# Re-interleaving the per-trip software pipeline of the two-layer graph kernel on Pool, ScalarE, VectorE and TensorE, with the `onex2` write split into its own step

A Trainium2 kernel in raw Bass, reviewed for correctness before it was run.

## The reference

~~~python
import numpy as np
import jax
import jax.numpy as jnp
def _softmax(x, axis=-1):
    return jax.nn.softmax(x, axis=axis)
def _gelu(x):
    return jax.nn.gelu(x, approximate=True)
def _silu(x):
    return jax.nn.silu(x)
def _sigmoid(x):
    return jax.nn.sigmoid(x)
def _layernorm(x, axis=-1, eps=1e-05):
    m = jnp.mean(x, axis=axis, keepdims=True)
    v = jnp.var(x, axis=axis, keepdims=True)
    return (x - m) / jnp.sqrt(v + eps)
def _scatter_add(tgt, idx, src, axis=0):
    return tgt.at[idx].add(src)
def _segment_sum(src, seg, n):
    return jax.ops.segment_sum(src, seg, n)
kernel_name = 'mk_adj_resnorm_d2_adj_r2_992918'
def setup_inputs(seed: int=0):
    np.random.seed(seed)
    _w = jnp.asarray
    def _rec_inputs():
        import jax
        import jax.numpy as jnp
        _gk = jax.random.key(seed)
        x = -6.813e-05 + 0.02003 * jax.random.normal(jax.random.fold_in(_gk, 1), (64, 128, 128), jnp.float32)
        _w = (1.0 + jnp.arange(128, dtype=jnp.float32)) ** (-0.5)
        _w = _w / _w.mean()
        _pij = jnp.clip(0.03125 * _w[:, None] * _w[None, :], 0.0, 1.0)
        _a = jax.random.uniform(jax.random.fold_in(_gk, 2), (64, 128, 128)) < _pij
        _af = _a.astype(jnp.float32)
        adj = _af
        return (x, adj)
    x, adj = _rec_inputs()
    def _L0_gnn_setup():
        import jax, jax.numpy as jnp
        import numpy as np
        C = 1.0
        MIN_NORM = 1e-15
        EPS = 1e-07
        def _sqnorm(x):
            return jnp.sum(x * x, axis=-1, keepdims=True)
        def _norm(x):
            return jnp.sqrt(jnp.maximum(_sqnorm(x), MIN_NORM))
        def _atanh(u):
            return jnp.arctanh(jnp.clip(u, -1.0 + EPS, 1.0 - EPS))
        def mobius_add(x, y, c):
            x2 = _sqnorm(x)
            y2 = _sqnorm(y)
            xy = jnp.sum(x * y, axis=-1, keepdims=True)
            num = (1.0 + 2.0 * c * xy + c * y2) * x + (1.0 - c * x2) * y
            den = 1.0 + 2.0 * c * xy + c * c * x2 * y2
            return num / jnp.maximum(den, MIN_NORM)
        def logmap0(p, c):
            sc = jnp.sqrt(c)
            pn = _norm(p)
            return p / pn / sc * _atanh(sc * pn)
        def logmap(p1, p2, c):
            sub = mobius_add(-p1, p2, c)
            sn = _norm(sub)
            lam = 2.0 / jnp.maximum(1.0 - c * _sqnorm(p1), MIN_NORM)
            sc = jnp.sqrt(c)
            return 2.0 / sc / lam * _atanh(sc * sn) * sub / sn
        def expmap(p, u, c):
            un = _norm(u)
            lam = 2.0 / jnp.maximum(1.0 - c * _sqnorm(p), MIN_NORM)
            sc = jnp.sqrt(c)
            second = jnp.tanh(sc * lam * un / 2.0) * u / (sc * un)
            return mobius_add(p, second, c)
        key = jax.random.key(seed)
        k1, k2, k3 = jax.random.split(key, 3)
        B, N, D = (1, 512, 128)
        x = jax.random.normal(k1, (B, N, D), jnp.float32) * 0.02
        adj = (jax.random.uniform(k2, (B, N, N)) < 0.05).astype(jnp.float32)
        att_w = jax.random.normal(k3, (2 * D,), jnp.float32) * 0.1
        att_b = jnp.zeros((), jnp.float32)
        return {'x': x, 'adj': adj, 'att_w': att_w, 'att_b': att_b}
    _L0_gnn_all = _L0_gnn_setup()
    _L0_gnn_in = {k: v for k, v in _L0_gnn_all.items() if k in ('att_w', 'att_b')}
    del _L0_gnn_all
    def _L1_gnn_setup():
        import jax, jax.numpy as jnp
        import numpy as np
        B, S, H, HID = (1, 512, 128, 128)
        LN_EPS = 1e-05
        def _layernorm(y, gamma, beta):
            mu = jnp.mean(y, axis=-1, keepdims=True)
            var = jnp.mean(jnp.square(y - mu), axis=-1, keepdims=True)
            return (y - mu) * jax.lax.rsqrt(var + LN_EPS) * gamma + beta
        key = jax.random.key(seed)
        ks = jax.random.split(key, 8)
        x = jax.random.normal(ks[0], (B, S, H), dtype=jnp.float32)
        adj = jax.random.uniform(ks[1], (B, S, S), dtype=jnp.float32)
        W1 = jax.random.normal(ks[2], (2 * H, HID), dtype=jnp.float32) / np.sqrt(2 * H)
        b1 = jnp.zeros((HID,), dtype=jnp.float32)
        W2 = jax.random.normal(ks[3], (HID, HID), dtype=jnp.float32) / np.sqrt(HID)
        b2 = jnp.zeros((HID,), dtype=jnp.float32)
        gamma = jnp.ones((HID,), dtype=jnp.float32)
        beta = jnp.zeros((HID,), dtype=jnp.float32)
        return {'x': x, 'adj': adj, 'W1': W1, 'b1': b1, 'W2': W2, 'b2': b2, 'gamma': gamma, 'beta': beta}
    _L1_gnn_all = _L1_gnn_setup()
    _L1_gnn_in = {k: v for k, v in _L1_gnn_all.items() if k in ('W1', 'b1', 'W2', 'b2', 'gamma', 'beta')}
    del _L1_gnn_all
    return {'x': x, 'adj': adj, 'L0_gnn_att_w': _L0_gnn_in['att_w'], 'L0_gnn_att_b': _L0_gnn_in['att_b'], 'L1_gnn_W1': _L1_gnn_in['W1'], 'L1_gnn_b1': _L1_gnn_in['b1'], 'L1_gnn_W2': _L1_gnn_in['W2'], 'L1_gnn_b2': _L1_gnn_in['b2'], 'L1_gnn_gamma': _L1_gnn_in['gamma'], 'L1_gnn_beta': _L1_gnn_in['beta']}
def reference(x, adj, L0_gnn_att_w, L0_gnn_att_b, L1_gnn_W1, L1_gnn_b1, L1_gnn_W2, L1_gnn_b2, L1_gnn_gamma, L1_gnn_beta):
    import jax
    import jax.numpy as jnp
    def _L0_gnn_ref(x, adj, att_w, att_b):
        import jax, jax.numpy as jnp
        import numpy as np
        C = 1.0
        MIN_NORM = 1e-15
        EPS = 1e-07
        def _sqnorm(x):
            return jnp.sum(x * x, axis=-1, keepdims=True)
        def _norm(x):
            return jnp.sqrt(jnp.maximum(_sqnorm(x), MIN_NORM))
        def _atanh(u):
            return jnp.arctanh(jnp.clip(u, -1.0 + EPS, 1.0 - EPS))
        def mobius_add(x, y, c):
            x2 = _sqnorm(x)
            y2 = _sqnorm(y)
            xy = jnp.sum(x * y, axis=-1, keepdims=True)
            num = (1.0 + 2.0 * c * xy + c * y2) * x + (1.0 - c * x2) * y
            den = 1.0 + 2.0 * c * xy + c * c * x2 * y2
            return num / jnp.maximum(den, MIN_NORM)
        def logmap0(p, c):
            sc = jnp.sqrt(c)
            pn = _norm(p)
            return p / pn / sc * _atanh(sc * pn)
        def logmap(p1, p2, c):
            sub = mobius_add(-p1, p2, c)
            sn = _norm(sub)
            lam = 2.0 / jnp.maximum(1.0 - c * _sqnorm(p1), MIN_NORM)
            sc = jnp.sqrt(c)
            return 2.0 / sc / lam * _atanh(sc * sn) * sub / sn
        def expmap(p, u, c):
            un = _norm(u)
            lam = 2.0 / jnp.maximum(1.0 - c * _sqnorm(p), MIN_NORM)
            sc = jnp.sqrt(c)
            second = jnp.tanh(sc * lam * un / 2.0) * u / (sc * un)
            return mobius_add(p, second, c)
        B, N, D = x.shape
        x_t = logmap0(x, C)
        left = x_t @ att_w[:D]
        right = x_t @ att_w[D:]
        att = jax.nn.sigmoid(left[:, :, None] + right[:, None, :] + att_b) * adj
        x_local = logmap(x[:, :, None, :], x[:, None, :, :], C)
        support_t = jnp.einsum('bij,bijd->bid', att, x_local)
        return expmap(x, support_t, C)
    def _L1_gnn_ref(x, adj, W1, b1, W2, b2, gamma, beta):
        import jax, jax.numpy as jnp
        import numpy as np
        B, S, H, HID = (1, 512, 128, 128)
        LN_EPS = 1e-05
        def _layernorm(y, gamma, beta):
            mu = jnp.mean(y, axis=-1, keepdims=True)
            var = jnp.mean(jnp.square(y - mu), axis=-1, keepdims=True)
            return (y - mu) * jax.lax.rsqrt(var + LN_EPS) * gamma + beta
        hi = jnp.einsum('bsh,hk->bsk', x, W1[:H])
        hj = jnp.einsum('bsh,hk->bsk', x, W1[H:])
        h = jax.nn.relu(hi[:, :, None, :] + hj[:, None, :, :] + b1)
        y = jnp.einsum('bijk,kl->bijl', h, W2) + b2
        y = _layernorm(y, gamma, beta)
        out = jnp.einsum('bij,bijh->bih', adj, y)
        return out
    x = _layernorm(x + _L0_gnn_ref(x, adj, L0_gnn_att_w, L0_gnn_att_b), axis=-1)
    x = _layernorm(x + _L1_gnn_ref(x, adj, L1_gnn_W1, L1_gnn_b1, L1_gnn_W2, L1_gnn_b2, L1_gnn_gamma, L1_gnn_beta), axis=-1)
    return x
_drawn_inputs = setup_inputs
def setup_inputs(seed=0):
    import zlib
    import numpy as np
    out = dict(_drawn_inputs(seed))
    spreads = {'L1_gnn_b1': (0.0, 0.1),
     'L1_gnn_b2': (0.0, 0.1),
     'L1_gnn_gamma': (1.0, 0.2),
     'L1_gnn_beta': (0.0, 0.1)}
    factors = {'L0_gnn_att_w': 3.809}
    for name, (base, spread) in spreads.items():
        noise = np.random.default_rng([zlib.crc32(name.encode()), seed]).standard_normal(out[name].shape)
        drawn = base * np.exp(spread * noise) if base else spread * noise
        out[name] = jnp.asarray(drawn.astype(out[name].dtype))
    for name, factor in factors.items():
        out[name] = (out[name] * factor).astype(out[name].dtype)
    return out
~~~

## The kernel before

This version passed the check below.

Parts that the change does not touch are left out, as marked.

~~~python
from contextlib import ExitStack
import concourse.bass as bass
from concourse import mybir
NB = 64
N = 128
D = 128
GB = 4
NG = NB // GB
W = GB * N
CH = 4
T = CH * 128
TILES = GB + 1
CAP = T + 128
PARTS = 3
ROWS = 4 * GB
X2, BB, LL, RR = range(4)
MIN_NORM = 1e-15
CLIP = 1.0 - 1e-7
LN_EPS = 1e-5
LOG_MIN_NORM = -34.538776394910684
ROW_STEPS, COL_STEPS, DENSE_ROW_STEPS = 28, 14, 8
UQ_STEP, DE_STEP = 13, 21
TINY = 2.0 ** -60
SIG_MAX = 1e19
ALU = mybir.AluOpType
ACT = mybir.ActivationFunctionType
# ... lines 27 to 30 left out
AX_X = mybir.AxisListType.X
GROUP_STEPS = """loaded adj_loaded adjt_loaded xt_loaded xm2 lr sqx x2 x2m lpn pn pcl at1 at2 xcol lrc rowsb rowst_ps rowst d2 bj_ps
lg bjs esig esigc lse den nm denc lnn lnd ls lsc uu ucl l1 l2 qe q2e w0 dl w1 wt mm sw xmp sqm sws uqm lun un zz ez
ga tx hh bns bna vare lv rs x1s x1a x1t_ps x1t scan degs dega off offc mid rank vt bsq bdiff bad
held bc bm rbm rpn xmr mmr run th dec rd newton
fin1 fin2 fin3 fbns fbna fvare flv frs fout stored rows frows cols""".split()
BATCH_STEPS = "tab t0 r1 t1 t2b absd si vg ie ies sj hps ht yps z ss lnv rstd sit ops osb".split()
ONCE_STEPS = "const selb w2sum w2c b2c ones badr nall okn flagf flag".split()
DENSE_STEPS = "loaded x1 x1t_ps x1t hps hidden_ready h y z sq lv r w o turned rows bns var lv2 rs out stored".split()
def two_graph_layers(nc, x_n, x_t, adj_n, adj_t, att_w, att_b, W1, b1, W2, b2, gamma, beta,
                     c_f32, c_fp16, c_sel, out, groups=NG):
    with ExitStack() as ctx:
        def sb(name, shape, dt=F32):
            return ctx.enter_context(nc.sbuf_tensor(name, shape, dt))
        sem = {n: ctx.enter_context(nc.semaphore(f"s_{n}"))
# ... lines 46 to 92 left out
        tiny = sb("tiny", [128, 80 * GB])
        tiny_names = """x2 bc bm hbm be rbm hx2 hbc hbm_ hbm2 hbe hrbm x2m lpn pn pcl at1 at2 rpn dat fac0 fac lcol
        xmr mmr c1 m1 m2 al ax bx xu t2 t3 t4 t5 t6 uq uqm lun un zz ez e1 re th run rho r2 s1 rxu tw0 tw nx de dec
        rd rr gg ga2 ga0 ga t7 t8 t9 vare lv rs ra rb rsn dg""".split()
        c = {n: tiny[:, GB * k:GB * (k + 1)] for k, n in enumerate(tiny_names)}
        fresh, held = tiny[:, 0:6 * GB], tiny[:, 6 * GB:12 * GB]
        h = dict(x2=c["hx2"], bc=c["hbc"], bm=c["hbm_"], hbm=c["hbm2"], be=c["hbe"], rbm=c["hrbm"])
        half_c = sb("half_c", [128, GB])
        vals = sb("vals", [128, ROWS])
        vv = vals[:, :].rearrange("p (b t) -> p t b", t=4)
# ... lines 103 to 146 left out
        banks = [ctx.enter_context(nc.psum_tensor(f"bank{k}", [128, 512], F32)) for k in range(8)]
# ... lines 148 to 168 left out
        class Chain:
            def __init__(self, eng, sem_, steps):
                self.eng, self.sem, self.steps = eng, sem_, steps
            def start(self, g):
                self.base, self.k = g * self.steps, 0
            def __call__(self, ins, wait=True):
                self.k += 1
                ins.then_inc(self.sem, 1)
                if wait:
                    self.eng.wait_ge(self.sem, self.base + self.k)
            def end(self):
# ... lines 180 to 254 left out
        def _(pool):
            tt = nc.gpsimd.tensor_tensor
            ones_c = ones_f[:, 0:GB]
            cols, rows = Chain(pool, sem["cols"], COL_STEPS), Chain(pool, sem["rows"], ROW_STEPS)
            def badness(g):
                pool.wait_ge(sem["adj_loaded"], 16 * g + 16)
# ... lines 261 to 291 left out
                tt(wt[:, :], w1[:, :], w0[:, :], ALU.mult).then_inc(sem["wt"], 1)
            def hold(g):
                if not first(g):
                    pool.wait_ge(sem["ga"], g)
                pool.wait_ge(sem["rbm"], g + 1)
                pool.wait_ge(sem["cols"], COL_STEPS * g + COL_STEPS)
                pool.wait_ge(sem["bm"], g + 1)
                if not first(g):
                    pool.wait_ge(sem["zz"], g)
                tt(held, fresh, ones_f[:, 0:6 * GB], ALU.mult).then_inc(sem["held"], 1)
            def cols_1(g):
                cols.start(g)
                pool.wait_ge(sem["x2"], g + 1)
                pool.wait_ge(sem["bc"], g + 1)
                pool.wait_ge(sem["const"], 16 * 11)
                pool.wait_ge(sem["ones"], 2)
                if not first(g):
                    pool.wait_ge(sem["held"], g)
                cols(tt(vv[:, BB, :], c["bc"], ones_c, ALU.mult), wait=False)
                cols(tt(vv[:, X2, :], c["x2"], ones_c, ALU.mult), wait=False)
                if not first(g):
                    pool.wait_ge(sem["sw"], g)
                tt(onex2[:, 1:2 * GB:2], c["x2"], ones_c, ALU.mult).then_inc(sem["xcol"], 1)
                pool.wait_ge(sem["bm"], g + 1)
                cols(tt(c["hbm"], c["bm"], half_c[:, :], ALU.mult))
                cols(tt(c["be"], c["hbm"], c["bc"], ALU.mult), wait=False)
            def cols_2(g):
                pool.wait_ge(sem["at1"], g + 1)
                pool.wait_ge(sem["at2"], g + 1)
                cols(tt(c["dat"], c["at1"], c["at2"], ALU.subtract))
                pool.wait_ge(sem["rpn"], g + 1)
                cols(tt(c["fac0"], c["dat"], c["rpn"], ALU.mult))
                cols(tt(c["fac"], c["fac0"], half_c[:, :], ALU.mult))
                pool.wait_ge(sem["lrc"], g + 1)
                cols(tt(vv[:, RR, :], lrs[:, 1:2 * GB:2], c["fac"], ALU.mult), wait=False)
                cols(tt(c["lcol"], lrs[:, 0:2 * GB:2], c["fac"], ALU.mult))
                cols(tt(vv[:, LL, :], c["lcol"], attb[:, :].to_broadcast([128, GB]), ALU.add))
            def split_rows(g):
                if not first(g):
                    pool.wait_ge(sem["rowst_ps"], g)
                ones_r = ones_f[:, 0:ROWS]
                cols(tt(rowsb[:, 0:ROWS], vals[:, :], ones_r, ALU.mult))
                cols(tt(q1[:, :], vals[:, :], rowsb[:, 0:ROWS], ALU.subtract))
                cols(tt(rowsb[:, ROWS:2 * ROWS], q1[:, :], ones_r, ALU.mult))
                cols(tt(q2[:, :], q1[:, :], rowsb[:, ROWS:2 * ROWS], ALU.subtract))
                tt(rowsb[:, 2 * ROWS:3 * ROWS], q2[:, :], ones_r, ALU.mult).then_inc(sem["rowsb"], 1)
                pool.wait_ge(sem["rowsb"], g + 1)
                cols.end()
            def rows_1(g):
                rows.start(g)
                pool.wait_ge(sem["held"], g + 1)
                pool.wait_ge(sem["sws"], g + 1)
                rows(tt(c["c1"], sws[:, 0:2 * GB:2], sws[:, 1:2 * GB:2], ALU.add))
                rows(tt(c["m1"], h["hbm"], c["c1"], ALU.mult), wait=False)
                pool.wait_ge(sem["xmr"], g + 1)
                rows(tt(c["bx"], h["be"], c["xmr"], ALU.mult), wait=False)
                rows(tt(c["m2"], h["bm"], c["xmr"], ALU.mult))
                rows(tt(c["al"], c["m2"], c["m1"], ALU.subtract))
                rows(tt(c["ax"], c["al"], h["x2"], ALU.mult))
                rows(tt(c["xu"], c["ax"], c["bx"], ALU.add))
                rows(tt(c["t2"], c["al"], c["xu"], ALU.mult), wait=False)
                rows(tt(c["t3"], c["al"], c["xmr"], ALU.mult), wait=False)
                pool.wait_ge(sem["mmr"], g + 1)
                rows(tt(c["t4"], h["be"], c["mmr"], ALU.mult))
                rows(tt(c["t5"], c["t3"], c["t4"], ALU.add))
                rows(tt(c["t6"], h["be"], c["t5"], ALU.mult))
                rows(tt(c["uq"], c["t2"], c["t6"], ALU.add))
            def rows_2(g):
                pool.wait_ge(sem["un"], g + 1)
                tt(c["zz"], c["un"], h["rbm"], ALU.mult).then_inc(sem["zz"], 1)
            def rows_3(g):
                pool.wait_ge(sem["run"], g + 1)
                pool.wait_ge(sem["th"], 3 * g + 3)
                rows(tt(c["rho"], c["th"], c["run"], ALU.mult))
                rows(tt(c["rxu"], c["rho"], c["xu"], ALU.mult), wait=False)
                rows(tt(c["r2"], c["rho"], c["rho"], ALU.mult))
                rows(tt(c["tw0"], c["rxu"], c["rxu"], ALU.add), wait=False)
                rows(tt(c["s1"], c["r2"], c["uqm"], ALU.mult))
                rows(tt(c["tw"], c["tw0"], ones_c, ALU.add), wait=False)
                rows(tt(c["t7"], h["x2"], c["s1"], ALU.mult))
                rows(tt(c["de"], c["t7"], c["tw"], ALU.add), wait=False)
                rows(tt(c["nx"], c["tw"], c["s1"], ALU.add))
            def rows_4(g):
                rows(tt(c["gg"], c["rho"], h["bc"], ALU.mult), wait=False)
                pool.wait_ge(sem["rd"], g + 1)
                rows(tt(c["t9"], c["rd"], c["nx"], ALU.mult))
                rows(tt(c["rr"], c["gg"], c["rd"], ALU.mult))
                rows(tt(c["t8"], c["rr"], c["al"], ALU.mult), wait=False)
                rows(tt(c["ga2"], c["rr"], h["be"], ALU.mult))
                rows(tt(c["ga0"], c["t8"], c["t9"], ALU.add))
                tt(c["ga"], c["ga0"], ones_c, ALU.add).then_inc(sem["ga"], 1)
# ... lines 383 to 396 left out
                    pool.wait_ge(sem["fbns"], g)
                    pool.wait_ge(sem["fout"], g)
                pool.wait_ge(sem["dega"], 2 * g + 2)
                pool.wait_ge(sem["const"], 16 * 11)
                tt(wide(fin1[:, :]), beb[:, :].unsqueeze(1).to_broadcast([128, GB, 128]),
                   spread(bt(deg_all, g, GB)), ALU.mult).then_inc(sem["fin1"], 1)
                pool.wait_ge(sem["fin1"], g + 1)
                pool.wait_ge(sem["e_osb"], GB * g + GB)
                tt(fin1[:, :], fin1[:, :], osb[:, :], ALU.add).then_inc(sem["fin2"], 1)
                settle(pool)
                pool.wait_ge(sem["fin2"], g + 1)
                pool.wait_ge(sem["x1a"], g + 1)
                tt(fin1[:, :], fin1[:, :], grp(x1_all, g), ALU.add).then_inc(sem["fin3"], 1)
            def body(a, b, e, f):
                if b is not None:
                    hold(b)
                if a is not None:
                    cols_1(a)
                    cols_2(a)
                    split_rows(a)
                if b is not None:
                    rows_1(b)
                    rows_2(b)
                    rows_3(b)
                    rows_4(b)
                    h_part(b)
                if a is not None:
                    rank_edges(a)
                    badness(a)
                    weights(a)
                if b is not None:
                    keep_x1(b)
                if e is not None:
                    finish(e)
            run_groups(pool, body)
        @block.scalar
        def _(act):
            fn = nc.scalar.activation
            nc.scalar.preload_act_table_set("natural_log_exp_and_others")
            act.wait_ge(sem["const"], 16 * 11)
            act.wait_ge(sem["ones"], 1)
# ... lines 438 to 440 left out
            def l0_x(g):
# ... lines 442 to 447 left out
                if not first(g):
                    act.wait_ge(sem["x2"], g)
                fn(sqx[:, :], grp(x_all, g), ACT.Square).then_inc(sem["sqx"], 1)
            def l0_norm(g):
# ... lines 452 to 495 left out
            def l0_w0(g):
# ... lines 497 to 499 left out
                fn(w0[:, :], q2e[:, :], ACT.Exp, scale=-1.0).then_inc(sem["w0"], 1)
            def l0_m(g):
                act.wait_ge(sem["sw"], g + 1)
                if not first(g):
# ... lines 504 to 508 left out
                fn(sqm[:, :], m_ps, ACT.Square).then_inc(sem["sqm"], 1)
            def l0_un(g):
                act.wait_ge(sem["uqm"], g + 1)
                fn(c["lun"], c["uqm"], ACT.Ln).then_inc(sem["lun"], 1)
# ... lines 513 to 555 left out
            def relu(g, k):
# ... lines 557 to 560 left out
                fn(ht[:, :], h_ps, ACT.Relu, bias=b1c[:, :]).then_inc(sem["e_ht"], 1)
            def keep_y(g, k):
                q, s = TILES * g + k, slot(k)
                act.wait_ge(sem["e_yps"], q + 1)
# ... lines 565 to 572 left out
                last.then_inc(sem["e_ss"], 1)
            def inv_std(g, k):
                q, s = TILES * g + k, slot(k)
                act.wait_ge(sem["e_ss"], q + 1)
# ... lines 577 to 580 left out
                fn(rstd[:, s, :], lnv[:, s, :], ACT.Exp, scale=-0.5).then_inc(sem["e_rstd"], 1)
            def finish(g):
                act.wait_ge(sem["fvare"], g + 1)
                fn(f["lv"], f["vare"], ACT.Ln).then_inc(sem["flv"], 1)
                act.wait_ge(sem["flv"], g + 1)
                fn(f["rs"], f["lv"], ACT.Exp, scale=-0.5).then_inc(sem["frs"], 1)
            def store(g):
                act.wait_ge(sem["fout"], g + 1)
                act.dma_start(grp(out, g), fo[:, :]).then_inc(sem["stored"], 16)
            def body(a, b, e, f):
                if a is not None:
                    l0_x(a)
                if e is not None:
                    relu(e, 0)
                if a is not None:
                    l0_norm(a)
                if e is not None:
                    distance(e, 2)
                if a is not None:
                    l0_atanh(a)
                if e is not None:
                    keep_y(e, 0)
                    inv_std(e, 0)
                if b is not None:
                    l0_m(b)
                if e is not None:
                    relu(e, 1)
                if a is not None:
                    l0_rows(a)
                if e is not None:
                    distance(e, 3)
                    keep_y(e, 1)
                    inv_std(e, 1)
                if b is not None:
                    l0_un(b)
                if a is not None:
                    l0_bc(a)
                if e is not None:
                    relu(e, 2)
                if b is not None:
                    l0_ez(b)
                if e is not None:
                    distance(e, 4)
                if a is not None:
                    l0_esig(a)
                if e is not None:
                    keep_y(e, 2)
                    inv_std(e, 2)
                if f is not None:
                    finish(f)
                if a is not None:
                    l0_lse(a)
                if e is not None:
                    relu(e, 3)
                if a is not None:
                    l0_logs(a)
                if e is not None:
                    keep_y(e, 3)
                    inv_std(e, 3)
                if b is not None:
                    l0_rs(b)
                if f is not None:
                    store(f)
                if a is not None:
                    l0_u(a)
                if e is not None:
                    relu(e, 4)
                if b is not None:
                    l0_x1t(b)
                if a is not None:
                    l0_at(a)
                if e is not None:
                    keep_y(e, 4)
                    inv_std(e, 4)
                if b is not None:
                    split0(b, 0)
                    distance(b, 0)
                    split1(b, 0)
                if a is not None:
                    l0_w0(a)
                if b is not None:
                    split0(b, 1)
                    distance(b, 1)
                    split1(b, 1)
                if a is not None:
                    bad(a)
            run_groups(act, body)
            act.wait_ge(sem["stored"], 16 * groups)
            def dense():
                with act.Fori(0, NB) as b:
                    act.wait_ge(sem["dense_loaded"], 32 * b + 32)
                    fn(g_x1, bt(x1_all, b), ACT.Copy).then_inc(sem["dense_x1"], 1)
                    act.wait_ge(sem["dense_x1t_ps"], b + 1)
                    fn(g_x1t, lg_ps[:, 0:128], ACT.Copy).then_inc(sem["dense_x1t"], 1)
# ... lines 675 to 694 left out
        def _(dve):
            v = nc.vector
            tt, ts, stt = v.tensor_tensor, v.tensor_scalar, v.scalar_tensor_tensor
            v.memset(one1[:, :], 1.0).then_inc(sem["ones"], 1)
            v.memset(half_c[:, :], 0.5)
            v.memset(eps1[:, :], LN_EPS)
            v.memset(rowsb[:, :], 0.0)
# ... lines 702 to 712 left out
            dve.wait_ge(sem["b2c"], 2)
            ts(b2c[:, :], b2b[:, :], b2s[:, :], None, ALU.add).then_inc(sem["b2c"], 1)
            dve.wait_ge(sem["b2c"], 3)
            v.memset(onesb[:, :], 1.0)
            setup = Chain(dve, sem["b2c"], 7)
            setup.base, setup.k = 3, 0
            setup(ts(b2p[:, 0, :], b2c[:, :], 1.0, None, ALU.mult))
            setup(tt(b2r[:, :], b2c[:, :], b2p[:, 0, :], ALU.subtract))
            setup(ts(b2p[:, 1, :], b2r[:, :], 1.0, None, ALU.mult))
            setup(tt(b2p[:, 2, :], b2r[:, :], b2p[:, 1, :], ALU.subtract))
            setup(ts(b2k[:, :], b2p[:, 0, :], ident[:, 0:1], None, ALU.mult))
            for n in range(1, PARTS):
                setup(stt(b2k[:, :], b2p[:, n, :], ident[:, n:n + 1], b2k[:, :], ALU.mult, ALU.add))
            setup.end()
            rows, frows = Chain(dve, sem["newton"], 3), Chain(dve, sem["frows"], 3)
            def x_sq(g):
                dve.wait_ge(sem["sqx"], g + 1)
                if not first(g):
                    dve.wait_ge(sem["held"], g)
                    dve.wait_ge(sem["cols"], COL_STEPS * g)
                v.tensor_reduce(c["x2"], wide(sqx[:, :]), AX_X, ALU.add).then_inc(sem["x2"], 1)
                dve.wait_ge(sem["x2"], g + 1)
                ts(c["x2m"], c["x2"], MIN_NORM, None, ALU.max).then_inc(sem["x2m"], 1)
                ts(c["bc"], c["x2"], -1.0, 1.0, ALU.mult, ALU.add).then_inc(sem["bc"], 1)
                dve.wait_ge(sem["bc"], g + 1)
                if not first(g):
                    dve.wait_ge(sem["rbm"], g)
                ts(c["bm"], c["bc"], MIN_NORM, None, ALU.max).then_inc(sem["bm"], 1)
            def reciprocals(g):
                dve.wait_ge(sem["bm"], g + 1)
                v.reciprocal(c["rbm"], c["bm"]).then_inc(sem["rbm"], 1)
                dve.wait_ge(sem["pn"], g + 1)
                ts(c["pcl"], c["pn"], CLIP, None, ALU.min).then_inc(sem["pcl"], 1)
                v.reciprocal(c["rpn"], c["pn"]).then_inc(sem["rpn"], 1)
            def keep_lr(g):
                dve.wait_ge(sem["lr"], g + 1)
                if not first(g):
                    dve.wait_ge(sem["cols"], COL_STEPS * g)
                ts(lrs[:, :], lr_ps, 1.0, None, ALU.mult).then_inc(sem["lrc"], 1)
            def clip_esig(g):
                dve.wait_ge(sem["esig"], g + 1)
                ts(esig[:, :], esig[:, :], SIG_MAX, None, ALU.min).then_inc(sem["esigc"], 1)
            def pairs_a(g):
                dve.wait_ge(sem["d2"], g + 1)
                if not first(g):
# ... lines 758 to 761 left out
                for u in range(GB):
                    last = stt(den[:, cut(u)], bjs[:, cut(u)], c["bc"][:, u:u + 1], d2_ps[:, cut(u)], ALU.mult, ALU.add)
                last.then_inc(sem["den"], 1)
                dve.wait_ge(sem["den"], g + 1)
                ts(den[:, :], den[:, :], MIN_NORM, None, ALU.max).then_inc(sem["denc"], 1)
            def pairs_b(g):
                dve.wait_ge(sem["lnn"], g + 1)
                dve.wait_ge(sem["lnd"], g + 1)
# ... lines 770 to 775 left out
                stt(qe[:, :], ls[:, :], 0.5, lnd[:, :], ALU.mult, ALU.add).then_inc(sem["qe"], 1)
            def clip_u(g):
                dve.wait_ge(sem["uu"], g + 1)
                if not first(g):
# ... lines 780 to 782 left out
            def dot_x(g):
# ... lines 784 to 788 left out
                v.tensor_reduce(c["xmr"], wide(xmp[:, :]), AX_X, ALU.add).then_inc(sem["xmr"], 1)
            def dot_m(g):
                dve.wait_ge(sem["sqm"], g + 1)
                v.tensor_reduce(c["mmr"], wide(sqm[:, :]), AX_X, ALU.add).then_inc(sem["mmr"], 1)
# ... lines 793 to 795 left out
            def recip_un(g):
                dve.wait_ge(sem["un"], g + 1)
                v.reciprocal(c["run"], c["un"]).then_inc(sem["run"], 1)
            def tanh(g):
                dve.wait_ge(sem["ez"], g + 1)
                ts(c["e1"], c["ez"], 1.0, None, ALU.add).then_inc(sem["th"], 1)
# ... lines 802 to 855 left out
            def ranks_b(g):
# ... lines 857 to 863 left out
                tt(bt(mid_all, g, GB), offc[:, :], bt(half_all, g, GB), ALU.add).then_inc(sem["mid"], 1)
            def split_r1(g, half):
                dve.wait_ge(sem["e_t0"], 2 * g + half + 1)
                if not first(g):
# ... lines 868 to 871 left out
            def split_t2(g, half):
                dve.wait_ge(sem["e_t1"], 2 * g + half + 1)
                tt(tb[:, 2 * half:2 * half + 2, 2, :], r1[:, half, :].rearrange("p (b k) -> p b k", b=2),
                   tb[:, 2 * half:2 * half + 2, 1, :], ALU.subtract).then_inc(sem["e_t2b"], 1)
            def row_hot(g, k):
                q, s = TILES * g + k, slot(k)
                dve.wait_ge(sem["e_absd"], q + 1)
# ... lines 879 to 919 left out
                settle(dve)
                dve.wait_ge(sem["fbns"], g + 1)
                for u in range(GB):
                    last = v.bn_aggr(fmv[:, 2 * u:2 * u + 2], fbns[:, 6 * u:6 * u + 6])
                last.then_inc(sem["fbna"], 1)
                dve.wait_ge(sem["fbna"], g + 1)
                ts(f["vare"], fmv[:, 1:2 * GB:2], LN_EPS, None, ALU.add).then_inc(sem["fvare"], 1)
            def finish_b(g):
                frows.start(g)
                dve.wait_ge(sem["frs"], g + 1)
                newton(f, frows)
                if not first(g):
                    dve.wait_ge(sem["stored"], 16 * g)
                for u in range(GB):
                    last = ts(fo[:, cut(u)], fin1[:, cut(u)], fmv[:, 2 * u:2 * u + 1], f["rsn"][:, u:u + 1],
                              ALU.subtract, ALU.mult)
                last.then_inc(sem["fout"], 1)
            def body(a, b, e, f):
                if a is not None:
                    ranks_a(a)
                    keep_lr(a)
                if e is not None:
                    col_hot(e, 1)
                if a is not None:
                    x_sq(a)
                if e is not None:
                    row_hot(e, 2)
                if a is not None:
                    ranks_b(a)
                    reciprocals(a)
                if e is not None:
                    ie_copy(e, 0)
                    ie_copy(e, 1)
                if b is not None:
                    dot_x(b)
                if e is not None:
                    row_hot_t(e, 0)
                    ie_copy(e, 2)
                    col_hot(e, 2)
                    row_hot(e, 3)
                if b is not None:
                    dot_m(b)
                if f is not None:
                    finish_a(f)
                if b is not None:
                    clip_uq(b)
                if e is not None:
                    row_hot_t(e, 1)
                if b is not None:
                    recip_un(b)
                    tanh(b)
                if e is not None:
                    ie_copy(e, 3)
                    col_hot(e, 3)
                    row_hot(e, 4)
                if f is not None:
                    finish_b(f)
                if a is not None:
                    clip_esig(a)
                if e is not None:
                    gamma_out(e, 0)
                    row_hot_t(e, 2)
                    ie_copy(e, 4)
                    col_hot(e, 4)
                if a is not None:
                    pairs_a(a)
                if b is not None:
                    recip_de(b)
                if a is not None:
                    pairs_b(a)
                if b is not None:
                    norm0_a(b)
                if e is not None:
                    gamma_out(e, 1)
                    row_hot_t(e, 3)
                if a is not None:
                    clip_u(a)
                if b is not None:
                    norm0_b(b)
                if e is not None:
                    gamma_out(e, 2)
                    row_hot_t(e, 4)
                if b is not None:
                    split_r1(b, 0)
                    split_t2(b, 0)
                    split_r1(b, 1)
                    row_hot(b, 0)
                    split_t2(b, 1)
                if e is not None:
                    gamma_out(e, 3)
                if b is not None:
                    col_hot(b, 0)
                    row_hot(b, 1)
            run_groups(dve, body)
            dve.wait_ge(sem["bad"], groups)
            v.tensor_reduce(fl[:, 0:1], bad_all[:, 0:groups], AX_X, ALU.add).then_inc(sem["badr"], 1)
            dve.wait_ge(sem["nall"], 2)
            ts(okn[:, 0:GB * groups], y_ps[:, 0:GB * groups], float(CAP), None, ALU.is_le).then_inc(sem["okn"], 1)
            ts(fl[:, 1:2], y_ps[:, 128:129], 0.0, None, ALU.is_le).then_inc(sem["okn"], 1)
            dve.wait_ge(sem["okn"], 2)
            v.tensor_reduce(fl[:, 2:3], okn[:, 0:GB * groups], AX_X, ALU.min).then_inc(sem["okn"], 1)
            dve.wait_ge(sem["okn"], 3)
            tt(fl[:, 3:4], fl[:, 1:2], fl[:, 2:3], ALU.mult).then_inc(sem["flagf"], 1)
            dve.wait_ge(sem["flagf"], 1)
            dve.wait_ge(sem["e_osb"], GB * groups)
            ts(flagi[:, :], fl[:, 3:4], -1.0, 1.0, ALU.mult, ALU.add).then_inc(sem["flag"], 1)
            def dense():
# ... lines 1027 to 1057 left out
        def _(pe):
# ... lines 1059 to 1062 left out
            pe.wait_ge(sem["b2c"], 10)
            def logits_raw(g, e):
                pe.wait_ge(sem["xt_loaded"], 16 * g + 16)
                if not first(g):
# ... lines 1067 to 1080 left out
            def spread_rows(g):
# ... lines 1082 to 1089 left out
                for u in range(GB):
                    mm(lg_ps[:, cut(u)], rowst[:, :], selv[:, RR, u, :], start=True, stop=False)
                    last = mm(lg_ps[:, cut(u)], selv[:, LL, u, :], rowst[:, :], start=False, stop=True)
                last.then_inc(sem["lg"], 1)
            def gram(g):
# ... lines 1095 to 1098 left out
                for u in range(GB):
                    d2 = d2_ps[:, cut(u)]
                    mm(d2, xts[:, cut(u)], xm2[:, cut(u)], start=True, stop=False)
                    mm(d2, rowst[:, :], selv[:, X2, u, :], start=False, stop=False)
                    last = mm(d2, selv[:, X2, u, :], rowst[:, :], start=False, stop=True)
                last.then_inc(sem["d2"], 1)
            def with_x(g):
# ... lines 1106 to 1108 left out
                pe.wait_ge(sem["bjs"], g + 1)
                pe.wait_ge(sem["xcol"], g + 1)
                for u in range(GB):
                    last = mm(sw_ps[:, 2 * u:2 * u + 2], wt[:, cut(u)], onex2[:, 2 * u:2 * u + 2], start=True, stop=True)
# ... lines 1113 to 1135 left out
            def row_ranks(g, k):
# ... lines 1137 to 1146 left out
                last.then_inc(sem["e_vg"], 1)
            def row_numbers(g, k, a):
                q, s = TILES * g + k, slot(k)
                pe.wait_ge(sem["e_si"], q + 1)
# ... lines 1151 to 1160 left out
            def gather(g, k):
# ... lines 1162 to 1167 left out
                for u, cols_ in spans:
                    for n in range(PARTS):
                        mm(h_ps[:, cols_], tb[:, u, n, 0:128], si[:, s, cols_], start=(n == 0), stop=False)
                        last = mm(h_ps[:, cols_], tb[:, u, n, 128:256], sj[:, s, cols_],
                                  start=False, stop=(n == PARTS - 1))
                last.then_inc(sem["e_hps"], 1)
            def second(g, k):
                q = TILES * g + k
                pe.wait_ge(sem["e_ht"], q + 1)
                if not (first(g) and k == 0):
                    pe.wait_ge(sem["e_z"], q)
                    pe.wait_ge(sem["e_ss"], q)
                for n in range(CH):
                    mm(y_ps[:, cut(n)], onesb[:, :], b2k[0:PARTS, :], start=True, stop=False)
                    last = mm(y_ps[:, cut(n)], ht[:, cut(n)], w2c[:, :], start=False, stop=True)
                last.then_inc(sem["e_yps"], 1)
            def add_rows(g, k):
                q, s = TILES * g + k, slot(k)
                pe.wait_ge(sem["e_sit"], q + 1)
                pe.wait_ge(sem["e_z"], q + 1)
                pe.wait_ge(sem["e_ies"], TILES * g + min(k + 2, TILES - 1) + 1)
                if not (first(g) and k == 1):
                    pe.wait_ge(sem["e_osb"], GB * g + k - 1)
                mm(o_ps, sit[:, 0, cut(k - 1)], z[:, 0, cut(k - 1)], start=True, stop=False)
                for n in range(CH):
                    last = mm(o_ps, sit[:, s, cut(n)], z[:, s, cut(n)], start=False, stop=(n == CH - 1))
                last.then_inc(sem["e_ops"], 1)
            def body(a, b, e, f):
                if a is not None:
                    logits_raw(a, e)
                if e is not None:
                    gather(e, 0)
                    row_ranks(e, 1)
                if a is not None:
                    offsets(a)
                if e is not None:
                    row_numbers(e, 0, a)
                    second(e, 0)
                if b is not None:
                    with_x(b)
                if e is not None:
                    row_numbers(e, 1, a)
                if e is not None:
                    gather(e, 1)
                    row_ranks(e, 2)
                    row_numbers(e, 2, a)
                if a is not None:
                    turn_rows(a)
                if e is not None:
                    second(e, 1)
                if a is not None:
                    spread_rows(a)
                if e is not None:
                    gather(e, 2)
                    row_ranks(e, 3)
                    row_numbers(e, 3, a)
                if a is not None:
                    gram(a)
                if e is not None:
                    second(e, 2)
                    add_rows(e, 1)
                if e is not None:
                    gather(e, 3)
                    row_ranks(e, 4)
                    row_numbers(e, 4, a)
                    second(e, 3)
                    add_rows(e, 2)
                if e is not None:
                    gather(e, 4)
                if b is not None:
                    turn_x1(b, a)
                if e is not None:
                    second(e, 4)
                if b is not None:
                    tables(b, 0)
                    tables(b, 1)
                if e is not None:
                    add_rows(e, 3)
                if b is not None:
                    row_ranks(b, 0)
                if e is not None:
                    add_rows(e, 4)
            run_groups(pe, body)
            pe.wait_ge(sem["dega"], 2 * groups)
            pe.wait_ge(sem["badr"], 1)
            mm(y_ps[:, 0:GB * groups], ones_f, deg_all[:, 0:GB * groups], start=True, stop=True).then_inc(sem["nall"], 1)
            mm(y_ps[:, 128:129], ones_f, fl[:, 0:1], start=True, stop=True).then_inc(sem["nall"], 1)
            def dense():
                with pe.Fori(0, NB) as b:
                    pe.wait_ge(sem["dense_x1"], b + 1)
                    nc.tensor.transpose(lg_ps[:, 0:128], g_x1, ident).then_inc(sem["dense_x1t_ps"], 1)
                    pe.wait_ge(sem["dense_x1t"], b + 1)
                    mm(h_ps[:, 0:128], w1c[:, 0:128], g_x1t, start=True, stop=True)
                    mm(h_ps[:, 128:256], w1c[:, 128:256], g_x1t, start=True, stop=True).then_inc(sem["dense_hps"], 1)
                    with pe.Fori(0, N) as i:
                        q = N * b + i
                        pe.wait_ge(sem["dense_h"], q + 1)
                        mm(y_ps[:, 0:128], g_h, w2c[:, :], start=True, stop=True).then_inc(sem["dense_y"], 1)
                        pe.wait_ge(sem["dense_w"], q + 1)
# ... lines 1267 to 1270 left out
def constants():
# ... lines 1272 to 1274 left out
    reset = np.tile((k > 0).astype(np.float32), (128, GB))
# ... lines 1276 to 1278 left out
    fp16 = np.concatenate([np.tile(e, (128, 1)), np.tile(e[:T] + 1, (128, 1)),
                           np.tile(e[T:] + 1, (128, GB)), np.tile(k + 1, (128, 1)),
# ... lines 1281 to 1286 left out
def kernel(**inputs):
# ... lines 1288 to 1300 left out
    }
    nc = bacc.Bacc("TRN2", target_bir_lowering=False, num_devices=1)
    aps = {}
    for name, v in arrays.items():
        arrays[name] = v = np.ascontiguousarray(v)
        aps[name] = nc.dram_tensor(name, v.shape, mybir.dt.from_np(v.dtype), kind="ExternalInput").ap()
    out = nc.dram_tensor("out", (128, NB * 128), F32, kind="ExternalOutput").ap()
# ... lines 1308 to 1311 left out
~~~

## The change

The kernel runs groups of four graphs through a software pipeline in which each trip works on stages `a`, `b`, `e` and `f` of different groups. The change reorders the steps inside each engine's `body` so that the `b` chain (`with_x`, `dot_x`, `l0_m`, `l0_un`, `recip_de`, the first layer norm) starts earlier and edge tiles fill the waiting time. The `onex2` column write moves out of `cols_1` into `keep_x2`, so the column chain no longer has a wait of its own for the previous group's `sw`. `x_sq` gains a wait on `xcol` so that `x2` is not overwritten while that later read is open.

~~~diff
--- before.py
+++ after.py
@@ -308,14 +308,16 @@
                 if not first(g):
                     pool.wait_ge(sem["held"], g)
                 cols(tt(vv[:, BB, :], c["bc"], ones_c, ALU.mult), wait=False)
                 cols(tt(vv[:, X2, :], c["x2"], ones_c, ALU.mult), wait=False)
-                if not first(g):
-                    pool.wait_ge(sem["sw"], g)
-                tt(onex2[:, 1:2 * GB:2], c["x2"], ones_c, ALU.mult).then_inc(sem["xcol"], 1)
                 pool.wait_ge(sem["bm"], g + 1)
                 cols(tt(c["hbm"], c["bm"], half_c[:, :], ALU.mult))
                 cols(tt(c["be"], c["hbm"], c["bc"], ALU.mult), wait=False)
+            def keep_x2(g):
+                pool.wait_ge(sem["x2"], g + 1)
+                if not first(g):
+                    pool.wait_ge(sem["sw"], g)
+                tt(onex2[:, 1:2 * GB:2], c["x2"], ones_c, ALU.mult).then_inc(sem["xcol"], 1)
             def cols_2(g):
                 pool.wait_ge(sem["at1"], g + 1)
                 pool.wait_ge(sem["at2"], g + 1)
                 cols(tt(c["dat"], c["at1"], c["at2"], ALU.subtract))
@@ -413,8 +415,9 @@
                 if a is not None:
                     cols_1(a)
                     cols_2(a)
                     split_rows(a)
+                    keep_x2(a)
                 if b is not None:
                     rows_1(b)
                     rows_2(b)
                     rows_3(b)
@@ -597,23 +600,24 @@
                 if e is not None:
                     distance(e, 2)
                 if a is not None:
                     l0_atanh(a)
+                if b is not None:
+                    l0_m(b)
                 if e is not None:
                     keep_y(e, 0)
                     inv_std(e, 0)
-                if b is not None:
-                    l0_m(b)
                 if e is not None:
                     relu(e, 1)
                 if a is not None:
                     l0_rows(a)
                 if e is not None:
                     distance(e, 3)
+                if b is not None:
+                    l0_un(b)
+                if e is not None:
                     keep_y(e, 1)
                     inv_std(e, 1)
-                if b is not None:
-                    l0_un(b)
                 if a is not None:
                     l0_bc(a)
                 if e is not None:
                     relu(e, 2)
@@ -644,15 +648,14 @@
                 if a is not None:
                     l0_u(a)
                 if e is not None:
                     relu(e, 4)
-                if b is not None:
-                    l0_x1t(b)
-                if a is not None:
-                    l0_at(a)
-                if e is not None:
                     keep_y(e, 4)
                     inv_std(e, 4)
+                if b is not None:
+                    l0_x1t(b)
+                if a is not None:
+                    l0_at(a)
                 if b is not None:
                     split0(b, 0)
                     distance(b, 0)
                     split1(b, 0)
@@ -729,8 +732,9 @@
                 dve.wait_ge(sem["sqx"], g + 1)
                 if not first(g):
                     dve.wait_ge(sem["held"], g)
                     dve.wait_ge(sem["cols"], COL_STEPS * g)
+                    dve.wait_ge(sem["xcol"], g)
                 v.tensor_reduce(c["x2"], wide(sqx[:, :]), AX_X, ALU.add).then_inc(sem["x2"], 1)
                 dve.wait_ge(sem["x2"], g + 1)
                 ts(c["x2m"], c["x2"], MIN_NORM, None, ALU.max).then_inc(sem["x2m"], 1)
                 ts(c["bc"], c["x2"], -1.0, 1.0, ALU.mult, ALU.add).then_inc(sem["bc"], 1)
@@ -936,43 +940,45 @@
                 last.then_inc(sem["fout"], 1)
             def body(a, b, e, f):
                 if a is not None:
                     ranks_a(a)
+                if e is not None:
+                    col_hot(e, 1)
+                if a is not None:
                     keep_lr(a)
-                if e is not None:
-                    col_hot(e, 1)
-                if a is not None:
-                    x_sq(a)
-                if e is not None:
-                    row_hot(e, 2)
-                if a is not None:
                     ranks_b(a)
-                    reciprocals(a)
                 if e is not None:
                     ie_copy(e, 0)
                     ie_copy(e, 1)
+                    row_hot(e, 2)
+                if a is not None:
+                    x_sq(a)
                 if b is not None:
                     dot_x(b)
+                if a is not None:
+                    reciprocals(a)
                 if e is not None:
                     row_hot_t(e, 0)
+                if b is not None:
+                    dot_m(b)
+                if e is not None:
                     ie_copy(e, 2)
                     col_hot(e, 2)
                     row_hot(e, 3)
-                if b is not None:
-                    dot_m(b)
                 if f is not None:
                     finish_a(f)
                 if b is not None:
                     clip_uq(b)
                 if e is not None:
                     row_hot_t(e, 1)
                 if b is not None:
                     recip_un(b)
-                    tanh(b)
                 if e is not None:
                     ie_copy(e, 3)
                     col_hot(e, 3)
                     row_hot(e, 4)
+                if b is not None:
+                    tanh(b)
                 if f is not None:
                     finish_b(f)
                 if a is not None:
                     clip_esig(a)
@@ -980,31 +986,30 @@
                     gamma_out(e, 0)
                     row_hot_t(e, 2)
                     ie_copy(e, 4)
                     col_hot(e, 4)
+                if b is not None:
+                    recip_de(b)
                 if a is not None:
                     pairs_a(a)
-                if b is not None:
-                    recip_de(b)
-                if a is not None:
-                    pairs_b(a)
                 if b is not None:
                     norm0_a(b)
                 if e is not None:
                     gamma_out(e, 1)
                     row_hot_t(e, 3)
-                if a is not None:
+                if b is not None:
+                    norm0_b(b)
+                if a is not None:
+                    pairs_b(a)
                     clip_u(a)
-                if b is not None:
-                    norm0_b(b)
                 if e is not None:
                     gamma_out(e, 2)
                     row_hot_t(e, 4)
                 if b is not None:
                     split_r1(b, 0)
+                    row_hot(b, 0)
+                    split_r1(b, 1)
                     split_t2(b, 0)
-                    split_r1(b, 1)
-                    row_hot(b, 0)
                     split_t2(b, 1)
                 if e is not None:
                     gamma_out(e, 3)
                 if b is not None:
@@ -1192,22 +1197,20 @@
                 for n in range(CH):
                     last = mm(o_ps, sit[:, s, cut(n)], z[:, s, cut(n)], start=False, stop=(n == CH - 1))
                 last.then_inc(sem["e_ops"], 1)
             def body(a, b, e, f):
-                if a is not None:
-                    logits_raw(a, e)
                 if e is not None:
                     gather(e, 0)
                     row_ranks(e, 1)
                 if a is not None:
+                    logits_raw(a, e)
                     offsets(a)
+                if b is not None:
+                    with_x(b)
                 if e is not None:
                     row_numbers(e, 0, a)
+                    row_numbers(e, 1, a)
                     second(e, 0)
-                if b is not None:
-                    with_x(b)
-                if e is not None:
-                    row_numbers(e, 1, a)
                 if e is not None:
                     gather(e, 1)
                     row_ranks(e, 2)
                     row_numbers(e, 2, a)
@@ -1233,18 +1236,16 @@
                     second(e, 3)
                     add_rows(e, 2)
                 if e is not None:
                     gather(e, 4)
+                    second(e, 4)
                 if b is not None:
                     turn_x1(b, a)
                 if e is not None:
-                    second(e, 4)
+                    add_rows(e, 3)
                 if b is not None:
                     tables(b, 0)
                     tables(b, 1)
-                if e is not None:
-                    add_rows(e, 3)
-                if b is not None:
                     row_ranks(b, 0)
                 if e is not None:
                     add_rows(e, 4)
             run_groups(pe, body)
~~~

## The check

The check is the build for the chip, then a run in the instruction-level simulator with its race detector on. The run must end, and the outputs must be finite and agree with the reference within bounds. The ways it can end:

A. it passes
B. a data race: two accesses to the same memory (SBUF, PSUM or DRAM) that nothing orders, a PSUM bank conflict among them
C. a semaphore race: a wait that different increments can meet, or an increment or clear that is not ordered with a wait and can change what the wait sees
D. deadlock or hang: instructions wait on each other for ever, whether the build finds the cycle, the simulator stops, or the run times out
E. NaN or inf turns up in an output or on the way
F. wrong values: finite, but they differ from the reference by more than the check allows
G. a read of memory that was never written or still holds another tile's data, or an access out of bounds
H. the build refuses the kernel: no space, an operand or instruction that the hardware rules do not allow, or a check of the builder such as low-precision accumulation
I. the chip stops the program with an error

## The review, before the run

Each engine executes its own stream in program order and meets the others only through semaphores (the Trainium skill, "Trainium Architecture — The Big Picture"). A reorder is therefore safe only if the waits and the program orders together contain no cycle. That is the first thing to trace.

**Pool, `keep_x2`.**
- `onex2` is read by `with_x(b)`. Its rewrite still waits `pool.wait_ge(sem["sw"], g)`. Safe.
- `c["x2"]` is now read later. The next writer, `x_sq`, has the new `dve.wait_ge(sem["xcol"], g)`, which the previous trip satisfies. Safe.
- The `cols` chain counts 4 + 6 + 4 = 14 = `COL_STEPS`; the moved instruction was never in it. The `rows` count stays 28.
- `weights(a)` still follows the `sw` wait in Pool order, so `wt` is not rewritten under the `sw` matmuls of `with_x`.

**PE.**
- `logits_raw`, `offsets`, `row_numbers` 0 to 4 and `turn_rows` keep their relative order, so waits keyed on `a` and `e` keep their meaning.
- `with_x(b)` now precedes `row_numbers(e, 0, a)`. In the trip with no `e`, the old code already ran it straight after `offsets(a)`, so in that trip it did not rely on those waits.
- `second(e, 4)` before `turn_x1(b, a)` matches `keep_y(e, 4)` before `l0_x1t(b)` on ScalarE.
- `add_rows(e, 3)` before `tables` needs `sit` and `e_osb` from earlier VectorE steps.

**VectorE tail.**
- `norm0_b` before `pairs_b` needs `l0_rs(b)`, which precedes `l0_u(a)` on ScalarE. No cycle.
- `recip_de` before `pairs_a` needs only Pool's `rows_3`, which follows `tanh`. No cycle.
- `split_r1(b, 1)` before `split_t2(b, 0)` uses separate halves of `r1`. ScalarE can reach `split0(b, 1)` without `t2b`.

**VectorE head against ScalarE head.** This place deserves the least trust. The new VectorE order is `ranks_a(a)`, `col_hot(e,1)`, `keep_lr(a)`, `ranks_b(a)`, `ie_copy(e,0)`, `ie_copy(e,1)`, `row_hot(e,2)`, `x_sq(a)`, `dot_x(b)`, `reciprocals(a)`. Before, `x_sq(a)` stood ahead of `row_hot(e,2)`.

The head of the ScalarE body is unchanged: `l0_x(a)`, `relu(e,0)`, `l0_norm(a)`, `distance(e,2)`, `l0_atanh(a)`.

Take the first trip with both stages, `a` = 2 and `e` = 0:
- `row_hot(0, 2)` has q = 5·0 + 2 and executes `dve.wait_ge(sem["e_absd"], q + 1)`, so it needs 3.
- The previous trip ran `distance(b, 0)` and `distance(b, 1)`, so `e_absd` stands at 2. The third increment comes from `distance(e, 2)`.
- On ScalarE `distance(e, 2)` stands behind `l0_norm(a)`. That body is not shown. It has to produce `lpn` and `pn`, since `reciprocals` waits on `pn` and feeds `l0_atanh` through `pcl`. So it must read `x2m` and wait for `x2m` to reach 3.
- `x2m` is incremented only in `x_sq(a)`: `ts(c["x2m"], c["x2"], MIN_NORM, None, ALU.max).then_inc(sem["x2m"], 1)`. On VectorE that now stands behind `row_hot(e, 2)`.

VectorE waits for `distance(0,2)`, ScalarE waits for `x_sq(2)`, and each is queued behind the other's wait. No other visible engine step produces `e_absd` or `x2m`. Trips 0 and 1 have no `e` and run through, so the stop comes in the third trip.

A second doubtful spot is `dot_x(b)` ahead of `reciprocals(a)` while `l0_m(b)` follows `l0_atanh(a)`. If `dot_x` reads a copy made by `l0_m`, that is another cycle, already in trip 1. Its placement suggests that it depends on PE's `with_x`, but its waits are hidden.

Numerics, shapes and dtypes do not change. Bank sharing in hidden lines leaves a small chance of a race reported earlier.

Chances: A 5%, B 4%, C 1%, D 88%, E 0%, F 1%, G 0%, H 1%, I 0%.

Forecast: D

## The result

The version deadlocked.

~~~text
DeadlockException: Deadlock detected!
simulate(): machine quiescent with 8 timeline(s) still parked — deadlock:
  core 0 I-1155: parked on SemWait { wait: SyncWait { sync_type: semaphore, id: 108, ant_name: Some("s_x2m"), wait_mode: sem_ge_imm, wait_value: Some(3), wait_reg: None }, receive_overhead_ns: 8 }
  core 0 I-1157: parked on DeviceAcquire { device: Engine { engine: Activation, component: WAIT_STAGE }, role: OTHER, parts: DeviceParts { mask: 65535, mode: 0 } }
  core 0 I-1160: parked on DeviceAcquire { device: Engine { engine: Activation, component: WAIT_STAGE }, role: OTHER, parts: DeviceParts { mask: 65535, mode: 0 } }
  core 0 I-2354: parked on SemWait { wait: SyncWait { sync_type: semaphore, id: 206, ant_name: Some("s_e_absd"), wait_mode: sem_ge_imm, wait_value: Some(3), wait_reg: None }, receive_overhead_ns: 7 }
  core 0 I-2357: parked on DeviceAcquire { device: Engine { engine: DVE, component: WAIT_STAGE }, role: OTHER, parts: DeviceParts { mask: 65535, mode: 0 } }
  core 0 I-372: parked on SemWait { wait: SyncWait { sync_type: semaphore, id: 107, ant_name: Some("s_x2"), wait_mode: sem_ge_imm, wait_value: Some(3), wait_reg: None }, receive_overhead_ns: 8 }
  core 0 I-3826: parked on SemWait { wait: SyncWait { sync_type: semaphore, id: 207, ant_name: Some("s_e_si"), wait_mode: sem_ge_imm, wait_value: Some(3), wait_reg: None }, receive_overhead_ns: 12 }
  core 0 I-94: parked on SemWait { wait: SyncWait { sync_type: semaphore, id: 172, ant_name: Some("s_vt"), wait_mode: sem_ge_imm, wait_value: Some(3), wait_reg: None }, receive_overhead_ns: 0 }
  Core 0: DVE waits for ACT, ACT waits for DVE.
  The program has branches, so an instruction said to be still to come may never run.
  Core 0: DVE is stuck at I-2354 (TensorScalarPtr, kernel.py:890): s_e_absd (Sem206) is 2 and must be >= 3. ACT I-1161 (Activation, kernel.py:557) would add 1, but comes 3 instructions after I-1155, where ACT is stuck; 22 more instructions would add to it.
  Core 0: ACT is stuck at I-1155 (Activation, kernel.py:456): s_x2m (Sem108) is 2 and must be >= 3. DVE I-2361 (TensorScalarPtr, kernel.py:739) would add 1, but comes 4 instructions after I-2354, where DVE is stuck; 2 more instructions would add to it.
  Core 0: SP is stuck at I-94 (EventSemaphore, just before kernel.py:225): s_vt (Sem172) is 2 and must be >= 3. PL I-476 (TensorTensor, kernel.py:275) would add 1, but comes 62 instructions after I-372, where PL is stuck; 2 more instructions would add to it.
[cut]
~~~

## The repair

A later version passed the same check. Against the failing version:

~~~diff
--- before.py
+++ after.py
@@ -589,23 +589,21 @@
                 fn(f["rs"], f["lv"], ACT.Exp, scale=-0.5).then_inc(sem["frs"], 1)
             def store(g):
                 act.wait_ge(sem["fout"], g + 1)
                 act.dma_start(grp(out, g), fo[:, :]).then_inc(sem["stored"], 16)
             def body(a, b, e, f):
                 if a is not None:
                     l0_x(a)
                 if e is not None:
                     relu(e, 0)
+                    distance(e, 2)
                 if a is not None:
                     l0_norm(a)
-                if e is not None:
-                    distance(e, 2)
-                if a is not None:
                     l0_atanh(a)
                 if b is not None:
                     l0_m(b)
                 if e is not None:
                     keep_y(e, 0)
                     inv_std(e, 0)
                 if e is not None:
                     relu(e, 1)
                 if a is not None:
~~~

## Why

The fault is an order cycle between VectorE and ScalarE. The two bodies are each sensible alone, but together they ask for opposite orders of two exchanges.

**Which trip.** The semaphore values fix it.
- `row_hot` executes `dve.wait_ge(sem["e_absd"], q + 1)` with `q = TILES * g + k` and `TILES` = 5. A wait for 3 means q = 2, so it is `row_hot(0, 2)`.
- `s_x2m` at 2 and awaited at 3 belongs to group 2.
- So this is the trip with `a` = 2 and `e` = 0.
- `e_absd` stands at 2 because `distance(0, 0)` and `distance(0, 1)` ran earlier, as `b` steps. The third increment must come from `distance(0, 2)`.

**Code order on VectorE, after the change.** `row_hot(e, 2)` stands first and `x_sq(a)` follows it. `x_sq` holds the only visible increment of `x2m`: `ts(c["x2m"], c["x2"], MIN_NORM, None, ALU.max).then_inc(sem["x2m"], 1)`.

**Code order on ScalarE, unchanged there.** `l0_norm(a)` stands first and `distance(e, 2)` follows it.

**Who waits for whom.** VectorE stops at `row_hot(0, 2)` and needs `distance(0, 2)`, which ScalarE holds behind `l0_norm(2)`. ScalarE stops at `l0_norm(2)` and needs `x_sq(2)`, which VectorE holds behind `row_hot(0, 2)`.

The tool says the same. DVE is stuck at I-2354 with `s_e_absd (Sem206) is 2 and must be >= 3`, and the ACT instruction that would add to it "comes 3 instructions after I-1155, where ACT is stuck". ACT is stuck at I-1155 with `s_x2m (Sem108) is 2 and must be >= 3`, and the DVE instruction that would add to it "comes 4 instructions after I-2354, where DVE is stuck".

Before the change, `x_sq(a)` stood ahead of `row_hot(e, 2)` on VectorE, so `l0_norm(2)` could run, then `distance(0, 2)`, then `row_hot(0, 2)`. The cause is moving `row_hot(e, 2)` ahead of `x_sq(a)` without a matching move on ScalarE.

**The other parked instructions are victims.**
- I-372 on Pool awaits `s_x2` at 3, which `x_sq(2)` would raise.
- SP awaits `s_vt`, which Pool would raise 62 instructions after I-372.
- I-3826 awaits `s_e_si` at 3, which fits `row_ranks(0, 2)` on PE.
- I-1157, I-1160 and I-2357 are queued behind the stuck instructions of their own engines.

**The repair.** It moves `distance(e, 2)` to directly after `relu(e, 0)`, ahead of `l0_norm(a)`. ScalarE can now raise `e_absd` to 3 before it waits for `x2m`. VectorE then passes `row_hot(0, 2)`, reaches `x_sq(2)`, and `l0_norm(2)` is released.

This cures the cycle: no wait was removed or weakened, and both engines now use the same order. The deleted `if e is not None:` and `if a is not None:` lines only merge branches. The repair leaves `keep_x2`, the `xcol` wait and the other reorders in place, so the passing run clears them of causing a failure of this check.

Putting `x_sq(a)` back ahead of `row_hot(e, 2)` would also break this cycle (not run in this combination).

**Not settled.** The bodies of `l0_norm` and `distance` are left out. That they wait on `x2m` and raise `e_absd` follows from the code order and the tool's account, not from printed lines.

## On a chip

A chip would very probably hang here as well, until the execution timeout. The code gives neither semaphore another visible producer, and the Trainium skill, "PSUM — Partial Sum Buffer", states that the ScalarE and VectorE queues are strict FIFO, so neither engine can reach past its blocked instruction; no run on a chip is shown.

## The review in hindsight

The review was right, in letter, engines, steps and trip. The deciding step was to write the new VectorE head beside the unchanged ScalarE head and put numbers on one trip: `row_hot(0, 2)` needs `e_absd` at 3, `distance(e, 2)` "stands behind `l0_norm(a)`", and `x_sq(a)` "now stands behind `row_hot(e, 2)`". The tool named the same two semaphores, both standing at 2 and awaited at 3.

The wait of `l0_norm` on `x2m` was inferred from the names `lpn`, `pn` and `reciprocals`, and the review said that the body was not shown. The run confirmed the inference.

The second suspicion, that `dot_x(b)` ahead of `reciprocals(a)` might close another cycle "already in trip 1", did not hold. `e_absd` had reached 2, which takes `distance(0, 1)`, and that stands after `l0_m(0)` in the same ScalarE trip. VectorE had also gone on to the next trip. The review marked this as depending on hidden waits, so it is no real flaw.

## What to carry to other kernels

When steps of a hand-synchronised pipeline are reordered on one engine, list for each moved step what it waits for and which steps now stand behind it. Then check on the producing engine that the awaited increment does not itself stand, directly or through a third engine, behind a wait for one of those steps. Do this with real semaphore values for the first trip in which all the stages concerned are present, since earlier trips can run clean: here the stop did not come until the trip with `a` = 2 and `e` = 0. If one engine swaps two exchanges, the partner engine must serve them in an order that fits.
